# A change to a kernel

A Trainium2 kernel in raw Bass. Each change is traced through the code before it is run; then its result is given, and at the end why.

## The inputs

The reference program's inputs, by name, type and shape:

~~~text
L0_attn_hidden_states: float32 [4, 512, 128]
L0_attn_Wq: float32 [128, 128]
L0_attn_bq: float32 [128]
L0_attn_Wqa: float32 [128, 16]
L0_attn_bqa: float32 [16]
L0_attn_Wk: float32 [128, 128]
L0_attn_bk: float32 [128]
L0_attn_Wka: float32 [128, 16]
L0_attn_bka: float32 [16]
L0_attn_Wt: float32 [128, 128]
L0_attn_bt: float32 [128]
L0_ffn_w_gate: float32 [352, 128]
L0_ffn_w_up: float32 [352, 128]
L0_ffn_w_down: float32 [128, 352]
L0_c: float32 [4, 128]
L0_wmod: float32 [128, 768]
L1_attn_W_in: float32 [2, 512, 128]
L1_attn_conv_w: float32 [2, 256, 4]
L1_attn_conv_b: float32 [2, 256]
L1_attn_W_x: float32 [2, 40, 256]
L1_attn_W_dt: float32 [2, 256, 8]
L1_attn_b_dt: float32 [2, 256]
L1_attn_A_log: float32 [2, 256, 16]
L1_attn_D: float32 [2, 256]
L1_attn_W_out: float32 [2, 128, 256]
L1_ffn_router_w: float32 [8, 128]
L1_ffn_w1: float32 [8, 128, 512]
L1_ffn_b1: float32 [8, 512]
L1_ffn_w2: float32 [8, 512, 128]
L1_ffn_b2: float32 [8, 128]
L1_c: float32 [4, 128]
L1_wmod: float32 [128, 768]
~~~

## The kernel

This version passes the check below. Parts that the changes do not touch are left out, as marked.

~~~python
from contextlib import ExitStack
import numpy as np
import concourse.bass as bass
from concourse import mybir
ALU = mybir.AluOpType
ACT = mybir.ActivationFunctionType
AX = mybir.AxisListType.X
F32 = mybir.dt.float32
BF16 = mybir.dt.bfloat16
U32 = mybir.dt.uint32
P = 128
B, S, D = 4, 512, 128
TB = S // P
# ... lines 14 to 20 left out
FF = 352
# ... lines 22 to 24 left out
ROUND_LOW = 2.0 ** 22 + 1.0
# ... lines 26 to 32 left out
E = 8
# ... lines 34 to 51 left out
def after(engine, semaphore, value):
    if not isinstance(value, int) or value > 0:
        engine.wait_ge(semaphore, value)
class Chain:
    def __init__(self, engine, sem):
        self.engine, self.sem, self.count = engine, sem, 0
# ... lines 58 to 63 left out
    def link(self, ins):
        self.need(self.mark(ins))
def adaln_kernel(nc, x_in, vecs_in, bt_in, b2_in, w_mod_in, w_attn_in, w_ffn_in, w_in_in, w_x_in, w_dt_in,
                 w_out_in, w_router_in, b1_in, w1_in, w2_in, xm_rows, out):
    with ExitStack() as ctx:
# ... lines 69 to 72 left out
        ps = ctx.enter_context(nc.psum_tensor("ps", [P, 8, 512], F32))
        ident = sb("ident", [P, P])
# ... lines 75 to 79 left out
        w_attn = sb("w_attn", [P, 5, D])
        x_tok = sb("x_tok", [P, NT, D])
        xn = sb("xn", [P, NT, D])
        hT = sb("hT", [P, T])
        silu_c = sb("silu_c", [P, 2 * B])
        mod_cols = sb("mod_cols", [P, 6, B])
        gates = sb("gates", [P, 4, B, D])
        shift_b = sb("shift_b", [P, B, D])
        scale_b = sb("scale_b", [P, B, D])
        stats = sb("stats", [P, NT, 6])
        mv = sb("mv", [P, NT, 2])
        std = sb("std", [P, NT])
        rstd = sb("rstd", [P, NT])
        nmr = sb("nmr", [P, NT])
        tmpA = sb("tmpA", [P, 4096])
        tmpB = sb("tmpB", [P, 4096])
        mqT, mkT = tmpA[:, 0:T], tmpA[:, T:2 * T]
        soft = tmpB[:, 0:T].rearrange("p (b s) -> p b s", b=B)
        weighted = tmpB[:, T:T + 512]
        wk_pooled = tmpB[:, T + 512:T + 1024].rearrange("p (b d) -> p b d", b=B)
        wt_pooled = tmpB[:, T + 1024:T + 1536].rearrange("p (b d) -> p b d", b=B)
        bt_gate = sb("bt_gate", [P, B, D])
        sc4 = sb("sc4", [P, 16, B])
        NQW = 6 * D + FF
        w_ffn = sb("w_ffn", [P, NQW])
        q_mag = sb("q_mag", [P, NQW])
        q_amax = sb("q_amax", [P, NQW // QB])
        q_scale = sb("q_scale", [P, 3, NQW // QB])
        q_inv = sb("q_inv", [P, 3, NQW // QB])
        big = sb("big", [P, 2 * IC * T])
        wgT = big[:, 0:2 * FF].rearrange("p (i f) -> p i f", i=2)
        wdT = big[:, 2 * FF:2 * FF + 3 * D].rearrange("p (k d) -> p k d", k=3)
        wd_gated = big[:, 2048:2048 + 3 * B * D].rearrange("p (b k d) -> p b k d", b=B, k=3)
        x4 = big[:, 4096:4096 + 2 * TB * D].rearrange("p (k t d) -> p k t d", k=2, t=TB)
        xqT = big[:, 5120:5120 + 2 * S].rearrange("p (k s) -> p k s", k=2)
        mag_x = big[:, 6144:6144 + TB * D]
        mag_h = big[:, 6656:6656 + 4 * FF].rearrange("p (k f) -> p k f", k=2)
        silu_g = tmpA[:, 0:4 * FF].rearrange("p (h t f) -> p h t f", h=2, t=2)
# ... lines 118 to 123 stand in the diff
            return hid[:, pair % 2, :, :].rearrange("p t f -> p (t f)")
        w_in = sb("w_in", [P, L, 2 * DI])
        w_x = sb("w_x", [P, L, IC, DR + 2 * NS])
        w_dt = sb("w_dt", [DR, L, DI])
        w_out = sb("w_out", [P, L, IC, D])
        a_neg = sb("a_neg", [P, L, IC, NS])
        uT = tmpA[:].rearrange("p (b i s) -> p b i s", b=B, i=IC)
        zT = tmpB[:].rearrange("p (b i s) -> p b i s", b=B, i=IC)
        dtT = big[:, 0:IC * T].rearrange("p (b i s) -> p b i s", b=B, i=IC)
        dtuT = big[:, IC * T:2 * IC * T].rearrange("p (b i s) -> p b i s", b=B, i=IC)
        SP = S + KC - 1
        XD, DTP = [4, 5], [6, 6, 6, 0]
        hs_all = sb("hs_all", [P, 2 * IC * S])
        hs = hs_all[:].rearrange("p (k i s) -> p k i s", k=2, i=IC)
        hc_all = sb("hc_all", [P, 4 * IC * S])
        mod_rows = hc_all[0:B, 0:6 * D].rearrange("p (j d) -> p j d", j=6)
        row_abs = hc_all[0:B, 6 * D:10 * D].rearrange("p (j d) -> p j d", j=4)
        row_sign = hc_all[0:B, 10 * D:14 * D].rearrange("p (j d) -> p j d", j=4)
        bc_parts = sb("bc_parts", [96, B, S], BF16)
        bc_mid = hs_all[0:2 * NS, 0:S].bitcast(BF16).rearrange("p (k s) -> p k s", k=2)
        bc_rest = hs_all[0:2 * NS, S:3 * S].rearrange("p (k s) -> p k s", k=2)
        dt_low = hs_all[0:DR, 3 * S:4 * S]
        splus = dtuT
        da = sb("da", [P, 2, IC, S])
        u_pad = hc_all[:, 0:2 * IC * SP].rearrange("p (b i s) -> p b i s", b=2, i=IC)
        hc = hc_all[:].rearrange("p (k i s) -> p k i s", k=4, i=IC)
        row_sel = sb("row_sel", [96, 2 * NS], BF16)
        dbu = sb("dbu", [P, 2, IC, S])
        c_row = sb("c_row", [P, 4, S])
        conv = c_row[:].rearrange("p (b i) s -> p b i s", b=2)
        y_sb = sb("y_sb", [P, IC, S])
        h1T = xn[:].rearrange("p t d -> p (t d)")
        DT_AT = [4, 8, 12]
        LAG = 3
        SHARE = [3, 6, 9, 12, 15]
        NORMAL = [n for n in range(NS) if n not in SHARE]
        ROWS_AHEAD, INC_AHEAD, OUT_AT, Y_AT, SKIP_AT = 3, 3, 5, 2, 8
        DA_BUF = {n: i % 2 for i, n in enumerate(NORMAL)}
# ... lines 162 to 173 left out
        def since(buf, n):
            return next(d for d in range(1, NS + 1) if buf.get((n - d) % NS) == buf[n])
# ... lines 176 to 249 left out
        q_x, q_h = ({n: sem(f"{n}_{of}") for n in ("q_scale", "q_divided", "q_mag", "q_rounded", "q_done")}
                    for of in ("x", "h"))
        f_wtr, f_wT, f_wd, f_xn, f_h = (sem(n) for n in ("f_wtr", "f_wT", "f_wd", "f_xn", "f_h"))
        f_tr, f_xqT, f_gu, f_silu, f_hid = (sem(n) for n in ("f_tr", "f_xqT", "f_gu", "f_silu", "f_hid"))
        f_htr, f_hqT, f_down, f_x = (sem(n) for n in ("f_htr", "f_hqT", "f_down", "f_x"))
# ... lines 255 to 279 left out
        def _(sp):
# ... lines 281 to 290 left out
            for dst, src in ((w_in, w_in_in), (w_x, w_x_in), (w_dt, w_dt_in), (w_out, w_out_in)):
                sp.dma_start(dst[:], src).then_inc(ld_mamba, 16)
            sp.wait_ge(f_wtr, 1)
            for dst, src in ((w_router[:], w_router_in), (b1[:], b1_in), *((b2_be[b * E:(b + 1) * E, :], b2_in[0, :, :]) for b in range(B))):
                sp.dma_start(dst, src).then_inc(ld_mamba, 16)
# ... lines 296 to 314 left out
        def _(pool):
# ... lines 316 to 319 left out
            nc.gpsimd.affine_select(out=ident[:], in_=ones[:], compare_op=ALU.is_equal, fill=0.0, base=0,
# ... lines 321 to 330 left out
            def divide(q, k, buf, slot):
                n = buf.shape[1] // QB
                pool.wait_ge(q["q_scale"], k + 1)
                nc.gpsimd.tensor_tensor(blocks(buf), blocks(buf), q_inv[:, slot, 0:n].unsqueeze(2).to_broadcast([P, n, QB]),
                                        ALU.mult).then_inc(q["q_divided"], 1)
            def rescale(q, k, buf, mag, slot):
                n = buf.shape[1] // QB
                pool.wait_ge(q["q_rounded"], k + 1)
                nc.gpsimd.tensor_tensor(blocks(buf), blocks(mag), q_scale[:, slot, 0:n].unsqueeze(2).to_broadcast([P, n, QB]),
                                        ALU.mult).then_inc(q["q_done"], 1)
            def modulate_x(b):
                pool.wait_ge(f_xn, b + 1)
                chain.link(nc.gpsimd.tensor_tensor(x4[:, b % 2, :, :], x4[:, b % 2, :, :],
                                                   scale_b[:, b, :].unsqueeze(1).to_broadcast([P, TB, D]), ALU.mult))
                nc.gpsimd.tensor_tensor(x4[:, b % 2, :, :], x4[:, b % 2, :, :],
                                        shift_b[:, b, :].unsqueeze(1).to_broadcast([P, TB, D]), ALU.add).then_inc(f_h, 1)
            divide(q_x, 0, w_ffn[:], 0)
            rescale(q_x, 0, w_ffn[:], q_mag[:], 0)
# ... lines 349 to 352 left out
            for b in range(B):
                pool.wait_ge(xn_ready, TB * (b + 1))
                xb = x_tok[:, b * TB:(b + 1) * TB, :]
                nc.gpsimd.tensor_tensor(xb, xb, bt_gate[:, b, :].unsqueeze(1).to_broadcast([P, TB, D]),
                                        ALU.add).then_inc(x_bias, 1)
# ... lines 358 to 367 left out
            for pair in range(2 * B + 1):
# ... lines 369 to 371 left out
                if pair < 2 * B:
                    divide(q_h, pair, hid_flat(pair), 1 + pair % 2)
                if pair:
                    rescale(q_h, pair - 1, hid_flat(pair - 1), mag_h[:, (pair - 1) % 2, :], 1 + (pair - 1) % 2)
# ... lines 376 to 380 left out
            for k in range(L * IC):
                ins = nc.gpsimd.tensor_scalar(diag_d[:, k, :], ident[:], vec(V_DV + k), None, ALU.mult)
# ... lines 383 to 430 left out
            chain.link(nc.gpsimd.tensor_tensor(gate_rest, score, aux[:, :, :, 2], ALU.subtract))
            chain.link(nc.gpsimd.tensor_copy(aux[:, :, :, 3], gate_rest))
            nc.gpsimd.tensor_tensor(aux[:, :, :, 4], gate_rest, aux[:, :, :, 3], ALU.subtract).then_inc(e_aux, 1)
            pool.wait_ge(e_hi, B)
            nc.gpsimd.tensor_tensor(x_rest, x_mod[:], x_parts[:, 0, :, :], ALU.subtract).then_inc(e_rest, 1)
            pool.wait_ge(e_rest, 1)
            pool.wait_ge(e_mid, 1)
            nc.gpsimd.tensor_tensor(x_parts[:, 2, :, :], x_rest, x_parts[:, 1, :, :], ALU.subtract).then_inc(e_lo, 1)
# ... lines 439 to 442 left out
            for e in range(E):
                if e == E - 2:
# ... lines 445 to 448 left out
                    nc.gpsimd.indirect_dma_start(out, bass.IndirectOffsetOnAxis(last_dst, 0), yl_sum, None,
                                                 compute_op=ALU.add).then_inc(added_last, 16)
                pool.wait_ge(e_list, e + 1)
                for b in range(B):
# ... lines 453 to 456 left out
                    nc.gpsimd.indirect_dma_start(out, bass.IndirectOffsetOnAxis(slot_row[:, e, b:b + 1], 0), yg[:, e % 2, b, :],
                                                 None, compute_op=ALU.add).then_inc(added[b], 16)
        @block.scalar
        def _(act):
            act.wait_ge(ld_vec, 16)
            nc.scalar.activation(silu_c[:], vec(V_CT, 2 * B), ACT.Silu).then_inc(c_ready, 1)
# ... lines 463 to 465 left out
            def magnitudes(q, k, buf, mag):
                act.wait_ge(q["q_divided"], k + 1)
                nc.scalar.activation(mag, buf, ACT.Abs, scale=ROUND).then_inc(q["q_mag"], 1)
            def gate_rows(layer, rows, gate):
                act.wait_ge(mod_mm, 2 + layer)
                nc.scalar.copy(mod_rows[:, rows, :], ps[0:B, 7, 0:(4 - 2 * layer) * D].rearrange("p (j d) -> p j d", d=D))
# ... lines 472 to 489 left out
            gate_rows(0, slice(0, 4), slice(0, 4, 3))
            modulated(2)
            modulated(3)
            for b in range(B):
                act.wait_ge(a_mq, b + 1)
                nc.scalar.activation(mqT[:, b * S:(b + 1) * S], ps[:, 4 + b, :], ACT.Identity,
                                     bias=vec(V_BQ)).then_inc(a_mqT, 1)
            keys(0)
            keys(1)
            exps(0, 0, 2)
            keys(2)
            keys(3)
            exps(0, 1, 2)
            magnitudes(q_x, 0, w_ffn[:], q_mag[:])
            act.wait_ge(mod_bc, 1)
            nc.scalar.copy(gates[:, 0, :, :], ps[:, 0:B, 0:D]).then_inc(mod_done, 1)
            act.wait_ge(a_pooled, B)
            exps(1, 0, 9)
            nc.scalar.copy(shift_b[:], ps[:, 0:B, D:2 * D])
            nc.scalar.activation(scale_b[:], ps[:, 0:B, 2 * D:3 * D], ACT.Identity, bias=1.0)
            nc.scalar.copy(gates[:, 1, :, :], ps[:, 0:B, 3 * D:4 * D]).then_inc(mod_done, 1)
            exps(1, 1, 9)
            act.preload_act_table(ACT.Sqrt)
            act.wait_ge(f_wtr, 1)
            nc.scalar.copy(wgT, ps[:, 4:6, 0:FF]).then_inc(f_wT, 1)
            nc.scalar.copy(wdT[:, 0:2, :], ps[:, 6, 0:2 * P].rearrange("p (k d) -> p k d", k=2)).then_inc(f_wT, 1)
            nc.scalar.copy(wdT[0:KD[2], 2, :], ps[0:KD[2], 6, 2 * P:3 * P]).then_inc(f_wT, 1)
            def deviations(g):
                ts = slice(g * NT // 2, (g + 1) * NT // 2)
                act.wait_ge(stat_ready, NT + (g + 1) * NT // 2)
                nc.scalar.activation(std[:, ts], mv[:, ts, 1], ACT.Sqrt, bias=eps[:, 0:1]).then_inc(std_ready, 1)
            def normalise_x(b):
                act.wait_ge(nmr_ready, b // 2 + 1)
                after(act, f_tr, b - 1)
                for j in range(TB):
                    t = b * TB + j
                    ins = nc.scalar.activation(x4[:, b % 2, j, :], x_tok[:, t, :], ACT.Identity, bias=nmr[:, t:t + 1],
                                               scale=rstd[:, t:t + 1])
                ins.then_inc(f_xn, 1)
# ... lines 529 to 539 stand in the diff
            normalise_x(0)
            normalise_x(1)
            deviations(1)
            act.preload_act_table(ACT.Silu)
            gate_rows(1, slice(4, 6), slice(0, 2))
            magnitudes(q_x, 1, x_flat(0), mag_x)
            act.wait_ge(mod_bc, 2)
            nc.scalar.copy(gates[:, 2:4, :, :].rearrange("p g (h k) d -> p h k g d", h=2),
                           ps[:, 6:8, :].rearrange("p h (k g d) -> p h k g d", k=2, g=2)).then_inc(mod_done, 1)
            evacuate_x(0)
            for pair in range(2 * B):
# ... lines 551 to 566 stand in the diff
            evacuate_hidden(2 * B - 1)
            act.wait_ge(stat_ready, 3 * NT)
            nc.scalar.activation(std[:], mv[:, :, 1], ACT.Sqrt, bias=eps[:, 0:1]).then_inc(std_ready, 1)
            act.preload_act_table(ACT.Silu)
            act.wait_ge(mod_col, 2)
            for b in range(B):
                act.wait_ge(norm_tr, B + b + 1)
                nc.scalar.activation(hT[:, b * S:(b + 1) * S], ps[:, b, :], ACT.Identity, bias=mod_cols[:, 2, b:b + 1],
                                     scale=mod_cols[:, 3, b:b + 1]).then_inc(hT_ready, 1)
            for l in range(L):
                q = sems[l]
                def softplus_exp(b):
                    act.wait_ge(q["m_abs"], b + 1)
                    nc.scalar.activation(splus[:, b, :, :], splus[:, b, :, :], ACT.Exp, scale=-1.0).then_inc(q["m_ln"], 1)
                def softplus_ln(b):
                    act.wait_ge(q["m_ln"], 2 * b + 1)
                    nc.scalar.activation(splus[:, b, :, :], splus[:, b, :, :], ACT.Ln, bias=1.0).then_inc(q["m_ln"], 1)
                if l:
                    act.wait_ge(c_sum, NS * B)
                for b in range(B + 2):
                    if b >= 2:
                        k = b % 2
                        act.wait_ge(q["m_xd"], b - 1)
                        after(act, q["m_dtp"], b - 2)
                        nc.scalar.copy(dt_low, ps[2 * NS:2 * NS + DR, XD[k], :]).then_inc(q["m_dtl"], 1)
                        nc.scalar.copy(bc_parts[0:2 * NS, b - 2, :], ps[0:2 * NS, XD[k], :]).then_inc(q["m_hi"], 1)
                    if b == B + 1:
                        softplus_ln(0)
                    if b < B:
                        act.wait_ge(q["m_in"], 2 * b + 1)
                        act.wait_ge(pad_ready, l + 1)
                        after(act, q["m_conv"], IC * (b - 1))
                        nc.scalar.copy(u_pad[:, b % 2, :, KC - 1:SP], ps[:, 0:2, :]).then_inc(q["m_u0"], 1)
                        after(act, q["m_u"], IC * (b - 1))
                        for i in range(IC):
                            ins = nc.scalar.activation(conv[:, b % 2, i, :], ps[:, i, :], ACT.Identity,
                                                       scale=vec(V_CW + (l * IC + i) * KC + KC - 1))
                        ins.then_inc(q["m_u0"], 1)
                    if b >= 2:
                        act.wait_ge(q["m_r1"], b - 1)
                        after(act, q["m_lo"], b - 3)
                        nc.scalar.copy(bc_mid[:, k, :], bc_rest[:, k, :]).then_inc(q["m_mid"], 1)
                        nc.scalar.copy(bc_parts[2 * NS:4 * NS, b - 2, :], bc_rest[:, k, :]).then_inc(q["m_mid"], 1)
                    if 0 < b <= B:
                        for i in range(IC):
                            act.wait_ge(q["m_conv"], IC * (b - 1) + i + 1)
                            nc.scalar.activation(uT[:, b - 1, i, :], conv[:, (b - 1) % 2, i, :], ACT.Silu,
# ... lines 614 to 620 left out
                    if b < B:
                        act.wait_ge(q["m_in"], 2 * b + 2)
                        nc.scalar.activation(zT[:, b, :, :], ps[:, 2:4, :], ACT.Silu).then_inc(q["m_z"], 1)
# ... lines 624 to 631 left out
                def store_h(b):
                    act.wait_ge(c_out, l * B + b)
                    cols = slice((b - 1) * S, b * S) if isinstance(b, int) else bass.ds((b - 1) * S, S)
                    nc.scalar.copy(h1T[:, cols], ps[:, OUT, :]).then_inc(c_h, 1)
                for b in turns(act, B):
                    for n in range(NS):
# ... lines 638 to 643 left out
                        nc.scalar.copy(c_row[:, n % 4, :], ps[:, CB, :]).then_inc(c_cs, 1)
# ... lines 645 to 648 left out
                        if n + ROWS_AHEAD in SHARE:
# ... lines 650 to 652 left out
                            nc.scalar.copy(b_row[:, shares(m) % 2, :], ps[:, CB, :]).then_inc(c_bs, 1)
# ... lines 654 to 658 left out
                if l + 1 < L:
                    act.preload_act_table(ACT.Silu)
# ... lines 661 to 670 left out
            for b in range(B):
                act.wait_ge(e_xm, b + 1)
                bank = ps[:, b, :].rearrange("p (t d) -> p t d", t=TB)
                nc.scalar.copy(x_mod[:, b * TB:(b + 1) * TB, :], bank)
                nc.scalar.copy(x_parts[:, 0, b * TB:(b + 1) * TB, :], bank).then_inc(e_hi, 1)
            act.wait_ge(e_rest, 1)
            nc.scalar.copy(x_parts[:, 1, :, :], x_rest).then_inc(e_mid, 1)
            def inputs(e):
                act.wait_ge(e_gather, e + 1)
                after(act, e_h, HC * (e - 1))
                for g in range(2):
                    ins = nc.scalar.copy(xg[:, e % 2, COL[2 * g]:COL[2 * g] + 2 * P], ps[:, XG, 2 * g * P:2 * (g + 1) * P])
# ... lines 683 to 685 left out
            nc.scalar.copy(xl, ps[:, YY + 1, 0:BE].rearrange("p (b e) -> p e b", b=B)).then_inc(l_xl, 1)
# ... lines 687 to 703 left out
        def _(pe):
# ... lines 705 to 714 left out
            def transposes(b):
                pe.wait_ge(xn_ready, TB * (b + 1))
                for j in range(TB):
                    mm = nc.tensor.transpose(ps[:, b, j * P:(j + 1) * P], xn[:, b * TB + j, :], ident[:])
# ... lines 719 to 749 left out
                project(b, a_mk, w_attn[:, 2, :], hT[:, b * S:(b + 1) * S])
            query_scores(2)
            query_scores(3)
            for b in range(2, B):
                project(b, a_mk, w_attn[:, 2, :], hT[:, b * S:(b + 1) * S])
            pe.wait_ge(mod_row, 1)
            for b in range(B):
                pe.wait_ge(a_mkT, b + 1)
                mm = nc.tensor.matmul(ps[:, b, :], ident[0:B, b:b + 1].to_broadcast([B, P]),
                                      mod_rows[:, 0:4, :].rearrange("p j d -> p (j d)"), start=True, stop=True)
            mm.then_inc(mod_bc, 1)
            for b in range(B):
                pe.wait_ge(a_pooled, b + 1)
                pe.wait_ge(a_mkT, b + 1)
                pe.wait_ge(a_exp_s, b + 1)
                project(4 + b, a_score, wk_pooled[:, b, :], mkT[:, b * S:(b + 1) * S])
            attended(0)
            attended(1)
            pe.wait_ge(q_x["q_done"], 1)
            pe.wait_ge(a_exp_s, 2 * B)
            for i in range(2):
                for k, n in enumerate(KD):
                    nc.tensor.transpose(ps[:, 4 + i, k * P:k * P + n], w_ffn[0:n, (3 * i + k) * D:(3 * i + k + 1) * D],
                                        ident[0:n, 0:n])
            for k, n in enumerate(KD):
                mm = nc.tensor.transpose(ps[0:n, 6, k * P:(k + 1) * P], w_ffn[:, 6 * D + k * P:6 * D + k * P + n], ident[:])
            mm.then_inc(f_wtr, 1)
            attended(2)
            attended(3)
            pe.wait_ge(ld_mod[1], 16)
            modulation_rows(1, 0, slice(2 * D, 3 * D))
            modulation_rows(1, D, slice(5 * D, 6 * D))
            modulation_cols(1, [0, 1, 3, 4], 7, 2 * D).then_inc(mod_mm, 1)
            pe.wait_ge(mod_row, 2)
            pe.wait_ge(mod_col, 2)
            pe.wait_ge(f_wT, 3)
            for b in range(B):
                mm = nc.tensor.matmul(ps[:, 6 + b // 2, (b % 2) * 2 * D:(b % 2 + 1) * 2 * D], ident[0:B, b:b + 1].to_broadcast([B, P]),
                                      mod_rows[:, 4:6, :].rearrange("p j d -> p (j d)"), start=True, stop=True)
# ... lines 789 to 798 stand in the diff
                pe.wait_ge(f_xqT, b + 1)
                after(pe, f_silu, pair)
# ... lines 801 to 807 stand in the diff
                pe.wait_ge(q_h["q_done"], pair + 1)
# ... lines 809 to 839 stand in the diff
            for b in range(B):
                pe.wait_ge(xn_ready, NT + TB * (b + 1))
                pe.wait_ge(f_x, 2 * B)
                for j in range(TB):
                    mm = nc.tensor.transpose(ps[:, b, j * P:(j + 1) * P], xn[:, b * TB + j, :], ident[:])
                mm.then_inc(norm_tr, 1)
            pe.wait_ge(ld_mamba, 96 + 32 * B)
            pe.wait_ge(consts, 7)
            for l in range(L):
                q = sems[l]
                src = [hT, h1T][l]
                def project_in(b, half):
                    if l:
                        pe.wait_ge(c_h, b + 1)
                    elif b == 0:
                        pe.wait_ge(hT_ready, B + 2 * (half + 1))
                    after(pe, q[["m_u0", "m_z"][half]], [2, 1][half] * b)
                    for i in range(IC):
                        mm = nc.tensor.matmul(ps[:, 2 * half + i, :], w_in[:, l, (2 * half + i) * P:(2 * half + i + 1) * P],
                                              src[:, b * S:(b + 1) * S], start=True, stop=True)
                    mm.then_inc(q["m_in"], 1)
                project_in(0, 0)
                for b in range(B + 2):
                    if b >= 2:
                        pe.wait_ge(q["m_dtl"], b - 1)
                        if b < B + 1:
                            after(pe, q["m_abs"], b - 2)
                        for i in range(IC):
                            mm = nc.tensor.matmul(ps[:, DTP[b - 2] + i, :], w_dt[:, l, i * P:(i + 1) * P], dt_low,
                                                  start=True, stop=True)
                        mm.then_inc(q["m_dtp"], 1)
                    if b < B:
                        project_in(b, 1)
                    if b + 1 < B:
                        project_in(b + 1, 0)
                    if 0 < b <= B:
                        pe.wait_ge(q["m_u"], IC * b)
                        after(pe, q["m_r1"], b - 2)
                        after(pe, q["m_dtl"], b - 2)
# ... lines 879 to 887 left out
                def add_state(at, n):
                    pe.wait_ge(c_hc, at + 1)
                    for i in range(IC):
                        mm = nc.tensor.matmul(ps[:, YS + i, :], ident[:], hc[:, n % 4, i, :], start=(n == 0),
                                              stop=(n == NS - 1))
                    mm.then_inc(c_sum, 1)
                def project_out(b):
# ... lines 895 to 897 left out
                    if l:
                        cols = slice(b * S, (b + 1) * S) if isinstance(b, int) else bass.ds(b * S, S)
                        mm = nc.tensor.matmul(ps[:, OUT, :], ident[:], hT[:, cols], start=False, stop=True)
# ... lines 901 to 946 left out
            for b in range(B):
                for j in range(TB):
                    mm = nc.tensor.transpose(ps[:, b, j * P:(j + 1) * P], h1T[:, (b * TB + j) * P:(b * TB + j + 1) * P],
                                             ident[:])
                mm.then_inc(m_back, 1)
            for b in range(B):
                pe.wait_ge(xn_ready, 2 * NT + TB * (b + 1))
                pe.wait_ge(m_x, B)
                for j in range(TB):
                    mm = nc.tensor.transpose(ps[:, b, j * P:(j + 1) * P], xn[:, b * TB + j, :], ident[:])
# ... lines 957 to 963 left out
            for c in range(TB):
                mm = nc.tensor.transpose(ps[0:BE, 5, c * P:(c + 1) * P],
                                         s_perm[:, c, :, :].rearrange("p b e -> p (b e)"), ident[:])
            mm.then_inc(e_str, 1)
            pe.wait_ge(hT_ready, 3 * B)
            for b in range(B):
                for j in range(TB):
                    mm = nc.tensor.transpose(ps[:, b, j * P:(j + 1) * P], hT[:, (b * TB + j) * P:(b * TB + j + 1) * P], ident[:])
                mm.then_inc(e_xm, 1)
            pe.wait_ge(e_slot, 1)
            for c in range(TB):
                mm = nc.tensor.transpose(ps[:, YY, c * BE:(c + 1) * BE], slot_be[:, c * P:(c + 1) * P], ident[0:BE, 0:BE])
# ... lines 976 to 993 left out
            def last_lists():
                pe.wait_ge(ld_last, 16)
                nc.tensor.transpose(ps[:, YY + 1, 0:BE], xl_rows, ident[0:BE, 0:BE]).then_inc(l_tr, 1)
                nc.tensor.matmul(ps[0:BE, YY, LG_AT:LG_AT + BE], last_at[:, 1:2].to_broadcast([BE, BE]), ident[0:BE, 0:BE],
# ... lines 998 to 1016 left out
            def last_outputs(e):
                own = slice(YL_AT + e, YL_AT + e + (B - 1) * E + 1, E)
                for c in range(HC):
                    src = gelu_last[:, c, :] if e == E - 1 else gelu[:, e % 2, c, 2 * P:2 * P + B]
                    mm = nc.tensor.matmul(ps[:, LIST, own], w2[:, e, c, :], src, start=(c == 0), stop=(c == HC - 1))
                return mm
            def outputs(e):
# ... lines 1024 to 1032 left out
                for pair in range(2):
                    after(pe, e_yd, 2 * e + pair - 1)
                    for j in range(2):
# ... lines 1036 to 1038 left out
                        if e == E - 2 and pair == 0 and j == 0:
                            pe.wait_ge(e_yld, 1)
                            nc.tensor.transpose(ps[0:BE, LIST, YLT_AT:YLT_AT + D], yl_cols, ident[:]).then_inc(e_yl, 1)
                    mm.then_inc(e_y, 1)
                    if e == E - 2 and pair == 0:
                        pe.wait_ge(e_yld, 2)
                        nc.tensor.matmul(ps[0:BE, LIST, 0:D], last_same, yl[:], start=True, stop=True).then_inc(e_yl, 1)
            pe.wait_ge(e_lo, 1)
            pe.wait_ge(e_aux, 1)
            pe.wait_ge(e_slot_tr, 1)
            gather(0)
            last_lists()
            pe.wait_ge(ld_w, 16 * 4)
            for e in range(E):
                hidden(e)
                if e + 2 == E:
                    last_hidden()
                if e + 1 < E:
                    gather(e + 1)
                outputs(e)
        @block.vector
        def _(dve):
            v = nc.vector
            chain = Chain(dve, dve_chain)
            def layer_norm_stats(first=0, count=NT):
                for t in range(first, first + count):
                    m = chain.mark(v.bn_stats(stats[:, t, :], x_tok[:, t, :]))
                for t in range(first, first + count):
                    chain.need(m - first - count + 1 + t)
                    v.bn_aggr(mv[:, t, :], stats[:, t, :]).then_inc(stat_ready, 1)
            def normalise(turn):
                dve.wait_ge(std_ready, turn)
                chain.link(v.reciprocal(rstd[:], std[:]))
                for t in range(NT):
                    v.tensor_scalar(xn[:, t, :], x_tok[:, t, :], mv[:, t, 0:1], rstd[:, t:t + 1], ALU.subtract,
                                    ALU.mult).then_inc(xn_ready, 1)
            def scales(q, buf, slot):
                n = buf.shape[1] // QB
                chain.link(v.tensor_reduce(q_amax[:, 0:n], buf.rearrange("p (n q) -> p n q", q=QB), AX, ALU.max,
                                           apply_absolute_value=True))
# ... lines 1079 to 1084 stand in the diff
                chain.link(v.scalar_tensor_tensor(buf, mag, ROUND_LOW, buf, ALU.max, ALU.add))
                v.scalar_tensor_tensor(mag, mag, ROUND_LOW, buf, ALU.max, ALU.subtract).then_inc(q["q_rounded"], 1)
            v.memset(da[:, :, :, 0:1], 0.0).then_inc(decay_zero, 1)
            for k in range(2):
                dve.wait_ge(ld_x[k], 16)
                layer_norm_stats(k * NT // 2, NT // 2)
            dve.wait_ge(mod_mm, 1)
            v.tensor_copy(mod_cols[:, 0, :], ps[:, 4, 0:B])
            v.tensor_scalar(mod_cols[:, 1, :], ps[:, 4, B:2 * B], 1.0, None, ALU.add).then_inc(mod_col, 1)
            normalise(1)
            def gate_signs(layer, rows):
                dve.wait_ge(mod_raw, 1 + layer)
                mine = slice(2 * layer, 2 * layer + 2)
                chain.link(v.tensor_scalar(row_sign[:, mine, :], mod_rows[:, rows, :], 0.0, 0.5, ALU.is_ge, ALU.subtract))
                v.scalar_tensor_tensor(mod_rows[:, rows, :], row_abs[:, mine, :], 2 * GATE_MIN, row_sign[:, mine, :],
                                       ALU.max, ALU.mult).then_inc(mod_row, 1)
            dve.wait_ge(ld_vec, 16)
            v.tensor_scalar(sc4[:, 0, 0:2], vec(V_BQA, 2), SCALE, None, ALU.mult)
            dve.wait_ge(ld_ffn, 16)
            scales(q_x, w_ffn[:], 0)
            gate_signs(0, slice(0, 4, 3))
            def pool_max(k, g, at):
                mine = slice(2 * g, 2 * g + 2)
                for b in range(2 * g, 2 * g + 2):
                    dve.wait_ge(a_score, k * B + b + 1)
                    m = chain.mark(v.reduce_max(sc4[:, at, b:b + 1], ps[:, 4 + b, :], AX))
                chain.need(m)
                chain.link(v.tensor_scalar(sc4[:, at, mine], sc4[:, at, mine], SCALE, sc4[:, 0, k:k + 1],
                                           ALU.mult, ALU.add))
                v.tensor_scalar(sc4[:, at + 1, mine], sc4[:, at, mine], -1.0, sc4[:, 0, k:k + 1],
                                ALU.mult, ALU.add).then_inc(a_bias, 1)
            def pool_sum(k, g, src, at):
                mine = slice(2 * g, 2 * g + 2)
                for b in range(2 * g, 2 * g + 2):
                    dve.wait_ge(a_exp_s, k * B + b + 1)
                    m = chain.mark(v.tensor_tensor_reduce(weighted, soft[:, b, :], src[:, b * S:(b + 1) * S], 1.0, 0.0,
                                                          ALU.mult, ALU.add, sc4[:, at + 3, b:b + 1]))
                    chain.need(m)
# ... lines 1123 to 1125 left out
                pool_sum(0, g, mqT, 1)
                for b in range(2 * g, 2 * g + 2):
                    v.tensor_scalar(wk_pooled[:, b, :], w_attn[:, 3, :], sc4[:, 6, b:b + 1], None,
                                    ALU.mult).then_inc(a_pooled, 1)
            def value_weights(g):
                pool_sum(1, g, mkT, 8)
                mine = slice(2 * g, 2 * g + 2)
                chain.link(v.tensor_tensor(sc4[:, 14, mine], sc4[:, 13, mine], sc4[:, 6, mine], ALU.mult))
                dve.wait_ge(mod_done, 1)
                for b in range(2 * g, 2 * g + 2):
                    chain.link(v.scalar_tensor_tensor(wt_pooled[:, b, :], w_attn[:, 4, :], sc4[:, 14, b:b + 1], ident[:],
                                                      ALU.mult, ALU.add))
                    v.tensor_tensor(wt_pooled[:, b, :], wt_pooled[:, b, :], gates[:, 0, b, :], ALU.mult).then_inc(a_pooled, 1)
            pool_max(0, 0, 1)
            pool_max(0, 1, 1)
            key_weights(0)
            key_weights(1)
            round_fp4(q_x, 0, w_ffn[:], q_mag[:])
            pool_max(1, 0, 8)
            pool_max(1, 1, 8)
            value_weights(0)
            value_weights(1)
            for b in range(B):
                dve.wait_ge(a_out, b + 1)
                dve.wait_ge(x_bias, b + 1)
                xb = x_tok[:, b * TB:(b + 1) * TB, :].rearrange("p t d -> p (t d)")
                v.tensor_tensor(xb, xb, ps[:, b, :], ALU.add).then_inc(a_x, 1)
                dve.wait_ge(a_x, b + 1)
                layer_norm_stats(b * TB, TB)
                if b % 2:
                    ts = slice((b - 1) * TB, (b + 1) * TB)
                    dve.wait_ge(std_ready, 2 + b // 2)
                    chain.link(v.reciprocal(rstd[:, ts], std[:, ts]))
                    v.scalar_tensor_tensor(nmr[:, ts], mv[:, ts, 0], -1.0, rstd[:, ts], ALU.mult, ALU.mult).then_inc(nmr_ready, 1)
            def scales_x(b):
                dve.wait_ge(f_h, b + 1)
                dve.wait_ge(q_x["q_done"], b + 1)
                scales(q_x, x_flat(b), 0)
# ... lines 1164 to 1170 stand in the diff
            own = mod_cols[:, 2:6, :].rearrange("p (j k) b -> p j k b", k=2)
            v.tensor_copy(own[:, :, 0, :], cols[:, :, 0, :])
            v.tensor_scalar(own[:, :, 1, :], cols[:, :, 1, :], 1.0, None, ALU.add).then_inc(mod_col, 1)
            gate_signs(1, slice(4, 6))
            round_fp4(q_x, 1, x_flat(0), mag_x)
            scales_x(1)
            for pair in range(2 * B):
# ... lines 1178 to 1184 stand in the diff
                scales(q_h, hid_flat(pair), 1 + pair % 2)
# ... lines 1186 to 1197 stand in the diff
            layer_norm_stats()
            dve.wait_ge(mod_done, 3)
            normalise(4)
            for l in range(L):
                q = sems[l]
                def softplus(b):
                    dve.wait_ge(q["m_ln"], 2 * b + 2)
                    dve.wait_ge(q["m_pos"], IC * (b + 1))
                    v.tensor_tensor(dtT[:, b, :, :], dtT[:, b, :, :], splus[:, b, :, :], ALU.add).then_inc(q["m_dt"], 1)
                if l:
                    dve.wait_ge(c_scan, B * NS)
                v.memset(u_pad[:, :, :, 0:KC - 1], 0.0).then_inc(pad_ready, 1)
                for b in range(B + 2):
                    if b >= 2:
                        k = b % 2
                        dve.wait_ge(q["m_hi"], b - 1)
                        after(dve, q["m_mid"], 2 * (b - 3))
                        after(dve, q["m_lo"], b - 3)
                        v.tensor_tensor(bc_rest[:, k, :], ps[0:2 * NS, XD[k], :], bc_parts[0:2 * NS, b - 2, :],
                                        ALU.subtract).then_inc(q["m_r1"], 1)
                        if b == B + 1:
                            if l == 0:
                                dve.wait_ge(a_exp, 1)
                                v.tensor_scalar(a_neg[:], a_neg[:], -1.0, None, ALU.mult).then_inc(a_ready, 1)
                            softplus(0)
                        dve.wait_ge(q["m_dtp"], b - 1)
                        for i in range(IC):
                            v.tensor_scalar(dtT[:, b - 2, i, :], ps[:, DTP[b - 2] + i, :], vec(V_BDT + l * IC + i), 0.0,
                                            ALU.add, ALU.max).then_inc(q["m_pos"], 1)
                    if b < B:
                        dve.wait_ge(q["m_u0"], 2 * b + 2)
                        marks = [0] * IC
                        for tap in range(KC - 1):
                            for i in range(IC):
                                if tap:
                                    chain.need(marks[i])
                                ins = v.scalar_tensor_tensor(conv[:, b % 2, i, :], u_pad[:, b % 2, i, tap:tap + S],
                                                             vec(V_CW + (l * IC + i) * KC + tap), conv[:, b % 2, i, :],
                                                             ALU.mult, ALU.add)
# ... lines 1237 to 1240 left out
                    if b >= 2:
                        dve.wait_ge(q["m_mid"], 2 * (b - 1))
                        v.tensor_tensor(bc_parts[4 * NS:6 * NS, b - 2, :], bc_rest[:, k, :], bc_mid[:, k, :],
                                        ALU.subtract).then_inc(q["m_lo"], 1)
# ... lines 1245 to 1248 left out
                for b in turns(dve, B):
                    for n in range(NS):
# ... lines 1251 to 1271 left out
                        v.tensor_tensor_scan(hs3[HS_BUF[n]], decay, step, 0.0, ALU.mult, ALU.add).then_inc(c_scan, 1)
# ... lines 1273 to 1275 left out
            for b in range(B):
# ... lines 1277 to 1282 left out
                v.tensor_tensor(xb, xb, gated, ALU.add).then_inc(m_x, 1)
# ... lines 1284 to 1289 left out
            v.tensor_tensor(s_tok, flat, s_red[:, 0, :].unsqueeze(2).to_broadcast([P, NT, E]),
                            ALU.subtract).then_inc(e_sh, 1)
# ... lines 1292 to 1304 left out
            chain.link(v.tensor_tensor_scan(slot_be, ones[0:BE, 0:1].to_broadcast([BE, S]), chosen, 0.0, ALU.mult, ALU.add))
# ... lines 1306 to 1310 left out
            chain.link(v.tensor_tensor(last_at[:, 1:2], last_at[:, 0:1], first_row[:], ALU.add))
# ... lines 1312 to 1332 left out
            def last_targets():
                chain.link(v.tensor_tensor(last_lower, last_same, lower, ALU.mult))
                chain.link(v.reduce_max(last_to[:, 0:1], last_lower, AX))
                chain.link(v.tensor_tensor(last_to[:, 1:2], spare_row, last_at[:, 1:2], ALU.subtract))
                chain.link(v.scalar_tensor_tensor(last_to[:, 2:3], last_to[:, 1:2], last_to[:, 0:1], last_at[:, 1:2],
                                                  ALU.mult, ALU.add))
# ... lines 1339 to 1342 left out
            def last_gated():
                dve.wait_ge(e_yl, 2)
                chain.link(v.tensor_tensor(yl[:], ps[0:BE, LIST, YLT_AT:YLT_AT + D], b2_be[:], ALU.add))
# ... lines 1346 to 1349 left out
            def slot_sums(e, pair):
                dve.wait_ge(e_y, 2 * e + pair + 1)
                after(dve, e_yg, B * (e - 1) + 2 * pair + 2)
                v.tensor_tensor(yb[:, pair, :, :], ps[:, YY + pair, 0:2 * D].rearrange("p (j d) -> p j d", j=2),
                                b2[:, e, :].unsqueeze(1).to_broadcast([P, 2, D]), ALU.add).then_inc(e_yd, 1)
# ... lines 1355 to 1384 left out
def _layout(x):
# ... lines 1386 to 1394 left out
    pad = lambda w: np.concatenate([w, np.zeros((3 * P - FF, D), w.dtype)]).reshape(3, P, D).transpose(1, 0, 2)
# ... lines 1396 to 1427 left out
~~~

## The check

Each version is built for the chip and then run in the instruction-level simulator with its race detector on. The run must end, and the outputs must be finite and agree with the reference within bounds. A version can fail by a data race, a semaphore race, a deadlock, NaN or inf, wrong values, a read of memory that it has not written, or a refusal by the build. The simulator fills memory that was never written with NaN and refuses most reads of bytes that still belong to an earlier tile.

## Change 1, to the kernel above

~~~diff
--- before.py
+++ after.py
@@ -118,6 +118,7 @@
         hid = tmpB[:, 0:4 * FF].rearrange("p (h t f) -> p h t f", h=2, t=2)
         hqT = tmpB[:, 4 * FF:4 * FF + 12 * P].rearrange("p (h t k n) -> p h t k n", h=2, t=2, k=3)
         KD = [P, P, FF - 2 * P]
+        GATE, UP, HIDT, MAG = 0, 2, 4, 6
         def x_flat(b):
             return x4[:, b % 2, :, :].rearrange("p t d -> p (t d)")
         def hid_flat(pair):
@@ -529,11 +530,11 @@
             def evacuate_x(b):
                 act.wait_ge(f_tr, b + 1)
                 after(act, f_gu, 2 * (b - 1))
-                nc.scalar.copy(xqT[:, b % 2, :], ps[:, 0, :]).then_inc(f_xqT, 1)
+                nc.scalar.copy(xqT[:, b % 2, :], ps[:, GATE, :]).then_inc(f_xqT, 1)
             def evacuate_hidden(pair):
                 act.wait_ge(f_htr, pair + 1)
                 after(act, f_down, pair - 1)
-                src = ps[:, 5:7, 0:3 * P].rearrange("p t (k n) -> p t k n", k=3)
+                src = ps[:, HIDT:HIDT + 2, 0:3 * P].rearrange("p t (k n) -> p t k n", k=3)
                 nc.scalar.copy(hqT[:, pair % 2, :, 0:2, :], src[:, :, 0:2, :])
                 nc.scalar.copy(hqT[0:KD[2], pair % 2, :, 2, :], src[0:KD[2], :, 2, :]).then_inc(f_hqT, 1)
             deviations(0)
@@ -551,16 +552,16 @@
                 b = pair // 2
                 act.wait_ge(f_gu, pair + 1)
                 after(act, f_hid, pair - 1)
-                nc.scalar.activation(silu_g[:, pair % 2, :, :], ps[:, 1:3, 0:FF], ACT.Silu).then_inc(f_silu, 1)
+                nc.scalar.activation(silu_g[:, pair % 2, :, :], ps[:, GATE:GATE + 2, 0:FF], ACT.Silu).then_inc(f_silu, 1)
+                if pair % 2 and b + 1 < B:
+                    evacuate_x(b + 1)
                 if pair >= 2:
                     evacuate_hidden(pair - 2)
-                if pair % 2 and b + 1 < B:
-                    evacuate_x(b + 1)
                 if pair % 2 == 0 and b + 1 < B:
                     act.wait_ge(q_x["q_done"], b + 2)
                     magnitudes(q_x, b + 2, x_flat(b + 1), mag_x)
-                after(act, q_h["q_done"], pair - 1)
-                magnitudes(q_h, pair, hid_flat(pair), mag_h[:, pair % 2, :])
+                after(act, q_h["q_rounded"], pair)
+                magnitudes(q_h, pair, hid[:, pair % 2, :, :], ps[:, MAG:MAG + 2, 0:FF])
                 if pair % 2 and b + 2 < B:
                     normalise_x(b + 2)
             evacuate_hidden(2 * B - 2)
@@ -789,10 +790,10 @@
             mm.then_inc(mod_bc, 1)
             def transpose_x(b):
                 pe.wait_ge(q_x["q_done"], b + 2)
-                after(pe, f_xqT, b)
+                after(pe, f_silu, 2 * b)
                 after(pe, a_x, B if b == 0 else 0)
                 for j in range(TB):
-                    mm = nc.tensor.transpose(ps[:, 0, j * P:(j + 1) * P], x4[:, b % 2, j, :], ident[:])
+                    mm = nc.tensor.transpose(ps[:, GATE, j * P:(j + 1) * P], x4[:, b % 2, j, :], ident[:])
                 mm.then_inc(f_tr, 1)
             def gate_and_up(pair):
                 b, h = divmod(pair, 2)
@@ -801,7 +802,7 @@
                 after(pe, f_hid, pair)
                 for i in range(2):
                     for j in range(2):
-                        mm = nc.tensor.matmul(ps[:, 1 + 2 * i + j, 0:FF], xqT[:, b % 2, (2 * h + j) * P:(2 * h + j + 1) * P],
+                        mm = nc.tensor.matmul(ps[:, GATE + 2 * i + j, 0:FF], xqT[:, b % 2, (2 * h + j) * P:(2 * h + j + 1) * P],
                                               wgT[:, i, :], start=True, stop=True)
                 mm.then_inc(f_gu, 1)
             def transpose_hidden(pair):
@@ -809,31 +810,31 @@
                 if pair == 0:
                     pe.wait_ge(mod_done, 3)
                 after(pe, f_hqT, pair)
+                after(pe, f_x, pair)
                 for j in range(2):
                     for k, n in enumerate(KD):
-                        mm = nc.tensor.transpose(ps[0:n, 5 + j, k * P:(k + 1) * P], hid[:, pair % 2, j, k * P:k * P + n],
+                        mm = nc.tensor.transpose(ps[0:n, HIDT + j, k * P:(k + 1) * P], hid[:, pair % 2, j, k * P:k * P + n],
                                                  ident[:])
                 mm.then_inc(f_htr, 1)
             def down(pair):
                 pe.wait_ge(f_hqT, pair + 1)
                 pe.wait_ge(f_wd, B)
-                after(pe, f_x, pair)
                 for j in range(2):
                     for k, n in enumerate(KD):
-                        mm = nc.tensor.matmul(ps[:, 7, j * P:(j + 1) * P], hqT[0:n, pair % 2, j, k, :],
+                        mm = nc.tensor.matmul(ps[:, HIDT + j, 3 * P:4 * P], hqT[0:n, pair % 2, j, k, :],
                                               wd_gated[0:n, pair // 2, k, :], start=(k == 0), stop=(k == 2))
                 mm.then_inc(f_down, 1)
             transpose_x(0)
             gate_and_up(0)
             for pair in range(2 * B):
+                if pair % 2 and pair // 2 + 1 < B:
+                    transpose_x(pair // 2 + 1)
                 if pair + 1 < 2 * B:
                     gate_and_up(pair + 1)
                 if pair >= 2:
                     down(pair - 2)
                 if pair:
                     transpose_hidden(pair - 1)
-                if pair % 2 == 0 and pair // 2 + 1 < B:
-                    transpose_x(pair // 2 + 1)
             down(2 * B - 2)
             transpose_hidden(2 * B - 1)
             down(2 * B - 1)
@@ -1079,6 +1080,13 @@
                 chain.link(v.tensor_scalar(q_scale[:, slot, 0:n], q_amax[:, 0:n], 1.0 / QMAX, 1e-12, ALU.mult, ALU.max))
                 chain.link(v.reciprocal(q_inv[:, slot, 0:n], q_scale[:, slot, 0:n]))
                 v.tensor_scalar(q_inv[:, slot, 0:n], q_inv[:, slot, 0:n], TIE_DOWN, None, ALU.mult).then_inc(q["q_scale"], 1)
+            def round_hidden(pair):
+                dve.wait_ge(q_h["q_divided"], pair + 1)
+                dve.wait_ge(q_h["q_mag"], pair + 1)
+                buf, mag = hid[:, pair % 2, :, :], ps[:, MAG:MAG + 2, 0:FF]
+                rounded = mag_h[:, pair % 2, :].rearrange("p (t f) -> p t f", t=2)
+                chain.link(v.scalar_tensor_tensor(buf, mag, ROUND_LOW, buf, ALU.max, ALU.add))
+                v.scalar_tensor_tensor(rounded, mag, ROUND_LOW, buf, ALU.max, ALU.subtract).then_inc(q_h["q_rounded"], 1)
             def round_fp4(q, k, buf, mag):
                 dve.wait_ge(q["q_divided"], k + 1)
                 dve.wait_ge(q["q_mag"], k + 1)
@@ -1164,7 +1172,7 @@
             def add_down(pair):
                 dve.wait_ge(f_down, pair + 1)
                 xh = x_tok[:, 2 * pair:2 * pair + 2, :]
-                v.tensor_tensor(xh, xh, ps[:, 7, 0:2 * P].rearrange("p (t d) -> p t d", t=2), ALU.add).then_inc(f_x, 1)
+                v.tensor_tensor(xh, xh, ps[:, HIDT:HIDT + 2, 3 * P:4 * P], ALU.add).then_inc(f_x, 1)
             scales_x(0)
             dve.wait_ge(mod_raw, 2)
             cols = ps[:, 7, 2 * D:2 * D + 4 * B].rearrange("p (j k b) -> p j k b", j=2, k=2)
@@ -1178,7 +1186,7 @@
                 b = pair // 2
                 dve.wait_ge(f_silu, pair + 1)
                 after(dve, f_htr, pair - 1)
-                v.tensor_tensor(hid[:, pair % 2, :, :], silu_g[:, pair % 2, :, :], ps[:, 3:5, 0:FF],
+                v.tensor_tensor(hid[:, pair % 2, :, :], silu_g[:, pair % 2, :, :], ps[:, UP:UP + 2, 0:FF],
                                 ALU.mult).then_inc(f_hid, 1)
                 dve.wait_ge(f_hid, pair + 1)
                 after(dve, q_h["q_done"], pair - 1)
@@ -1186,12 +1194,12 @@
                 if pair % 2 == 0 and 0 < b < B - 1:
                     scales_x(b + 1)
                 if pair:
-                    round_fp4(q_h, pair - 1, hid_flat(pair - 1), mag_h[:, (pair - 1) % 2, :])
+                    round_hidden(pair - 1)
+                if pair >= 2:
+                    add_down(pair - 2)
                 if pair % 2 == 0 and b + 1 < B:
                     round_fp4(q_x, b + 2, x_flat(b + 1), mag_x)
-                if pair >= 2:
-                    add_down(pair - 2)
-            round_fp4(q_h, 2 * B - 1, hid_flat(2 * B - 1), mag_h[:, 1, :])
+            round_hidden(2 * B - 1)
             add_down(2 * B - 2)
             add_down(2 * B - 1)
             dve.wait_ge(f_x, 2 * B)
~~~

### Trace

1. The diff, hunk by hunk.
- Names: GATE=0, UP=2, HIDT=4, MAG=6, so gate holds banks 0-1, up 2-3, hidden transposes 4-5, magnitudes 6-7.
- ACT `evacuate_x` keeps bank 0; `evacuate_hidden` moves from banks 5-6 to 4-5.
- ACT loop: silu reads banks 0-1; `evacuate_x(b + 1)` goes before `evacuate_hidden(pair - 2)`; hidden magnitudes go to PSUM 6-7 after `q_rounded >= pair`.
- PE `transpose_x` waits `f_silu` 2b in place of `f_xqT` b; gate/up write 0-3.
- PE `transpose_hidden` takes over the `f_x` wait from `down`, which now writes columns 384:512 of banks 4-5.
- PE loop: `transpose_x` moves to the start of odd pairs.
- DVE: new `round_hidden` (reads 6-7, writes SBUF `mag_h`); `add_down` reads 4-5; hid reads 2-3; `add_down` precedes the x rounding.

2. Issue orders.
- PE: tx0, gu0 | p0: gu1 | p1: tx1, gu2, th0 | p2: gu3, down0, th1 | p3: tx2, gu4, down1, th2 | ... | p7: down5, th6 | down6, th7, down7.
- ACT: p1: silu1, evac_x1, mag_h1, normalise2; p2: silu2, evac_h0, mag x2, mag_h2; p3: silu3, evac_x2, evac_h1, mag_h3, normalise3.
- DVE: p2: hid2, scales h2, scales_x(2), round_hidden(1), add_down(0), round x2.

3. Can x's transpose overwrite gate values in bank 0 still being read? `transpose_x(b)` runs at pair 2b-1 and waits `after(pe, f_silu, 2 * b)`. For b=1 that is silu0 and silu1 complete, and gu1 is the last gate writer. For b=3 it is 6, so silu5 is complete. The next writer of bank 0, `gate_and_up(2b)`, has `pe.wait_ge(f_xqT, b + 1)`, so the evacuation is over. For odd pairs, `after(pe, f_silu, pair)` and `after(pe, f_hid, pair)` free banks 0-3. The removed `f_xqT` b wait is implied by gu(2b-2). Closed.

4. First uses. Banks 0-3 held the attention outputs, and `after(pe, a_x, B if b == 0 else 0)` in tx0 waits until DVE has added all four. Banks 4-5 held weight transposes, and `pe.wait_ge(f_wT, 3)` precedes in PE order. Banks 6-7 held the second `mod_bc`; ACT waits `mod_bc` 2 and copies them before its loop. DVE's bank 7 `cols` read ends in `mod_col` 2, which PE awaited before that `mod_bc`. Mag_h0 then follows ACT's own copy in the strict FIFO, and its `q_divided` wait descends from silu0, issued after that copy. Closed.

5. Banks 4-5 now have two tenants. Does `down` disturb the transposes, or collide with their reader? `down(0)` waits `f_hqT` 1, carried by the second of the two ACT copies, so ACT has left. Only then does `start=(k == 0)` clear the bank's written bits. The Trainium skill's PSUM page says such a start clears bits over the whole bank and not data; nothing else is accumulating there, since the three k steps for each j run consecutively in that j's own bank. Columns 0:384 and 384:512 are disjoint.
`th1` is next in PE order and waits `f_x` 1, so DVE has finished reading `down0`. evac_h1 waits `f_htr` 2, after that. Last: th7 waits `f_hqT` 7 and `f_x` 7; down7 waits `f_hqT` 8. Moving `f_x` out of `down(pair)` loses nothing because `th(pair)` precedes it. Closed.

6. The magnitudes have one PSUM buffer instead of two SBUF ones. ACT's mag_h(pair) waits `after(act, q_h["q_rounded"], pair)`. For pair 1 that is round_hidden(0), whose last instruction carries the increment and whose first was chained before it. So DVE is out of 6-7 before ACT writes again. DVE's read waits `q_mag` pair+1. Closed.

7. `mag_h` is now written by DVE, but `round_hidden` has no `q_done` wait. Can it overwrite values Pool still reads? Round_hidden(p-1) writes slot (p-1)%2, last read by rescale p-3, so `q_done >= p-2` is needed. In the same iteration, before `scales`, DVE has passed `after(dve, q_h["q_done"], pair - 1)`, which is p-1. For the final round_hidden(7), 6 is needed and iteration 7 waited for 6. Closed with one to spare.

8. Legality and shapes. ACT reads `hid` [P,2,352] and writes fp32 [P,2,352] over two banks. `scalar_tensor_tensor` has one PSUM tensor (mag) and one SBUF tensor (buf). `rounded` splits 704 into 2x352. `add_down` pairs [P,2,128] with [P,2,128], one in PSUM. Pool's rescale still reads SBUF `mag_h`, so GpSimd keeps off PSUM. Partitions 96-127 of the k=2 transpose are not read, because the second copy stops at `KD[2]`. Closed.

9. Does a cycle form? ACT p1 evac_x1 needs tx1, which needs silu1 (already issued on ACT) and x1 rescaled. That needs round x1 at the end of DVE p0, which needs mag x1 from ACT p0. ACT p3 evac_x2 now blocks evac_h1. It needs tx2, hence round x2 at the end of DVE p2, behind add_down(0), which needs down0, which needs evac_h0 from ACT p2. None of these needs evac_h1.
Mag_h2 needs round_hidden(1), behind scales_x(2), which needs normalise2 from ACT p1, and mag_h1 from ACT p1. Th1 needs `f_x` 1 from DVE p2; hid3 needs `f_htr` 2, which follows. The order holds.

10. Pool's placing of the x rescale and the `f_wd` increments is in omitted lines. If the x2 rescale stands after h2's rescale, that needs round_hidden(2) on DVE p3, which needs hid3 (silu3, `f_htr` 2), scales h3 and mag_h2; none waits on tx2. Round x2 now follows add_down(0), hence `f_wd` 4. A cycle would need Pool to gate the weights behind the x2 rescale, and no printed line shows that.

11. The tail. th7 needs `f_x` 7, given by add_down(6) after round_hidden(7), which needs only mag_h7 from ACT p7. evac_h(7) waits `f_down` 7, and down6 precedes th7. The normalisation transposes of banks 0-3 wait `f_x` 2B. That follows round_hidden(7) and all hid products on DVE, so banks 2-3 and 6-7 are free; silu7 preceded hid7. Closed.

12. `xqT`, `x4` and `hqT` reuse. evac_x2 waits `f_gu` 2, so gu0 and gu1 no longer read slot 0. normalise2 waits `f_tr` 1. evac_h(pair) waits `f_down` pair-1. These waits still count the same events. Closed.

13. Weighing. No fault follows from the printed lines. The riskiest new access is `down` sharing banks 4-5 with the hidden transposes, closed by `pe.wait_ge(f_hqT, pair + 1)` and the moved `after(pe, f_x, pair)`. Next is DVE's write of `mag_h`, closed by the `q_done` wait before `scales`. The residue is Pool's unseen order. The forecast is a pass.

Verdict before the run: it passes the check (chance of passing: 87 in 100).

### Result

The version passed the check. It also gave the right result on a Trainium2 chip.

## Why change 1 passed

A near version failed with a data race:

~~~text
PsumBankConflict: PSUM bank conflict (core 0): PE WRITE(ps) and the earlier DVE READ(ps) both use PSUM bank 4, partitions 0-31, and nothing orders them: the earlier instruction is DVE instruction #195 and engine PE is only synchronized with DVE instructions through #194.
Prior Instruction I-4633 : DVE TensorTensor wait:S[f_down]>=1 out=[dt.float32@x_tok_set:[[2048, 128], [1, 256]]] in=[dt.float32@x_tok_set:[[2048, 128], [1, 256]], dt.float32@ps_set+2432:[[4096, 128], [512, 2], [1, 128]]] op=AluOpType.add  update:S[f_x]++1
[cut]
~~~

From that version to this one:

~~~diff
--- before.py
+++ after.py
@@ -811,5 +811,5 @@
                     pe.wait_ge(mod_done, 3)
                 after(pe, f_hqT, pair)
-                after(pe, f_x, pair - 1)
+                after(pe, f_x, pair)
                 for j in range(2):
                     for k, n in enumerate(KD):
~~~

The easiest place to break is banks 4-5, where `transpose_hidden` and `down` now take turns: transposes in columns 0:384, the down product in 384:512. By the Trainium skill's PSUM page, collisions go by bank and quadrant, so disjoint columns do not help; DVE must finish reading `down(pair - 1)` before PE transposes the next pair.

The line is `after(pe, f_x, pair)` in `transpose_hidden`. `f_x` is incremented once per `add_down`, so for pair 1 it waits for `add_down(0)`.

The near version had `after(pe, f_x, pair - 1)`. For pair 1 that is 0, and `after` then issues no wait. The message's DVE instruction waits `S[f_down]>=1`, writes `x_tok` and reads `ps_set+2432`, which is 4 × 512 + 384: `add_down(0)` starting in bank 4. The PE writer is not named; it is likely `transpose_hidden(1)`, next after `down(0)`. Its `q_done` wait of 2 leads back to `round_hidden(1)`, just before `add_down(0)` on DVE, likely #194 against #195.

The conflict rule comes from the message and the skill page; the ordering comes from the code. In the other direction, `pe.wait_ge(f_hqT, pair + 1)` keeps `down` off the banks until ACT has copied the transposes.

The trace in hindsight. Step 5 decided it: it named the shared banks 4-5 and the `f_x` 1 wait of th1, exactly what the near run lacks. One wording in step 7 is false: "Closed with one to spare" does not hold on the last trip, where round_hidden(7) needs `q_done` 6 and iteration 7 waited for exactly 6; nothing is spare there, though it suffices. Step 11 also miscounts: evac_h(7) waits `f_down` 6, from `after(act, f_down, pair - 1)`, and not 7; 6 is enough, since down5 was the last reader of its `hqT` slot. Step 10 rested on Pool's left-out order of the x rescale and the `f_wd` increments; the completed run settles that no cycle forms. The chip run gave the right result as well.

To carry over. When a matmul output moves into the unused columns of a PSUM bank that another producer writes, check that the next write to that bank is ordered after the reader's last read, here by the exact count of its release `f_x`, since disjoint columns still conflict.
